# A change to a kernel

A Trainium2 kernel in raw Bass. Each change is traced through the code before it is run; then its result is given, and at the end why.

## The inputs

From the reference program:

~~~python
kernel_name = 'mk_gnn_resnorm_d4_gnn_r8_ae1fa6'
~~~

The reference program's inputs, by name, type and shape:

~~~text
x: float32 [12500, 16]
src: int32 [400000]
dst: int32 [400000]
edge_attr_16: float32 [400000, 16]
edge_type_230: int32 [400000]
edge_type_90: int32 [400000]
edge_weight: float32 [400000]
L0_gnn_W1: float32 [16, 128]
L0_gnn_b1: float32 [128]
L0_gnn_W2: float32 [128, 256]
L0_gnn_b2: float32 [256]
L0_gnn_root: float32 [16, 16]
L1_gnn_W1: float32 [32, 16]
L1_gnn_b1: float32 [32]
L1_gnn_W2: float32 [16, 32]
L1_gnn_b2: float32 [16]
L2_gnn_rel_weight: float32 [230, 16, 16]
L2_gnn_loop_weight: float32 [16, 16]
L2_gnn_rel_emb: float32 [230, 16]
L3_gnn_Ws: float32 [16, 16]
L3_gnn_Wa: float32 [1, 48]
L3_gnn_weight: float32 [30, 16, 16]
L3_gnn_w_comp: float32 [90, 30]
~~~

## The kernel

This version passes the check below. Parts that the changes do not touch are left out, as marked.

~~~python
from contextlib import ExitStack
import numpy as np
import concourse.bass as bass
from concourse import mybir
F32 = mybir.dt.float32
I32 = mybir.dt.int32
BF16 = mybir.dt.bfloat16
F16 = mybir.dt.float16
F32R = mybir.dt.float32r
ALU = mybir.AluOpType
ACT = mybir.ActivationFunctionType
AXX = mybir.AxisListType.X
P = 128
EVENTS = [
    "order_in", "order_psum", "order_known", "sort_counts_in", "sort_tri_in", "sort_tri_psum", "sort_starts",
    "pool_consts", "kb2_clear", "b2_vt", "zeroed", "w_staged", "split_done", "parts1", "parts2", "parts3", "parts4", "dst_used", "same_in", "b2_o",
    "wrel_psum", "wrel_sb", "wvec_psum", "wvec_sb", "tri_in", "tri_psum", "end_ready", "root_t", "root_vt", "root_o",
    "root_used", "cnt_sqrt_in", "cnt_sqrt", "deg_in", "deg_sqrt", "c1_v", "c1_t", "c1_vt", "c1_h", "c1_relu", "c1_o",
    "c1_used", "lp_v", "lp_t", "lp_vt", "lp_o", "lp_used", "log_in", "log_sqrt", "log_rat", "log_ln", "lp_n2",
    "lp_tanh", "agg_n2", "agg_n",
] + ["ln_in", "ln_out", "banks_set"] \
  + ["tab", "strad_in", "strad_out", "strad_used", "out_ready"]
def build_gnn(nc, x, src, dst, attr, type230, type90, weight, w0a, b0a, w0b, b0b, root0,
              w1a, b1a, w1b, b1b, relw, loopw, relemb, Ws, Wa, bases, comp, out):
    N, C = x.shape
    E = src.shape[0]
    HID = w0a.shape[1]
    CC = C * C
# ... lines 29 to 31 left out
    assert C == 16 and HID == P and E % P == 0
    TILES = E // P
    CH = 25
    NCH = TILES // CH
    S = 5
    IT = NCH // S
    assert CH * NCH == TILES and S * IT == NCH
    NQ, NJ = 125, 100
    assert NQ * NJ == N
    PAIRS = [(2 * j, min(2, CH - 2 * j)) for j in range((CH + 1) // 2)]
    NPR = len(PAIRS)
    QUADS = [(4 * i, min(4, CH - 4 * i)) for i in range((CH + 3) // 4)]
    NQD = len(QUADS)
    RH = R2 // 2
    assert 2 * RH == R2 and RH <= P
    NF = NJ * C
    BLK = [(8 * C * b, min(8 * C, NF - 8 * C * b)) for b in range((NF + 8 * C - 1) // (8 * C))]
    CW = [17, 16, 16, 17, 32]
    GW = [32, 16, 16, 16, 17]
    GA = [32, 16, 16, 17, 17]
    CI = [16, 0, 0, 17, 16]
    PK = [0, 12, 12, 5, 7]
    NPK = max(PK)
    def first_pick(l):
        return CH - PK[l]
    BK, JR = 5, NJ // 5
    JC = C * JR
    PW = [0, C, C, C, C + 1]
    PCOL = [(w * JR + 1) // 2 * 2 for w in PW]
    GRP = [(0, 3), (3, 3), (6, 3), (9, 3)]
    RGRP = [[], [], [], [(0, 3), (3, 2)], [(0, 2), (2, 2), (4, 2), (6, 1)]]
    NPG = [len(g) for g in RGRP]
    NGR = len(GRP)
    HALF = [(0, 12), (12, CH - 12)]
    NCOL = NPK
    PRIOR = [3, 3, 2, 2, 5]
    PICKED = [1, 2, 3, 4]
    RPK = max(PK[3:])
    assert max(n * PW[l] * JR for l in (3, 4) for _, n in RGRP[l]) <= 1600
    LOADS = [2, 2, 2, 1, 2]
    NAT = (CH + 7) // 8
    GROUPS = [[(slice(k, CH, 8), len(range(k, CH, 8))) for k in range(8)], None, None] + [
        [(slice(CH - PK[l] + t, CH - PK[l] + t + n), n) for t, n in RGRP[l]] + [(slice(t, t + n), n) for t, n in QUADS] for l in (3, 4)]
    BANKS = [[(2 * (k % 2), 2) for k in range(8)], None, None, [(0, 3), (4, 2)] + [(4 * (i % 2), 4) for i in range(6)] + [(3, 1)],
             [(0, 2), (2, 2), (4, 2), (6, 1)] + [(2 * (i % 3), 2) for i in range(6)] + [(6, 1)]]
    MATS = [0, 3, 4]
    SB = [25, 25, 25, 25, 15]
    SP_BLOCKS = [[(r, min(SB[l], NJ - r)) for r in range(0, NJ, SB[l])] for l in range(5)]
    CURV, MIN_NORM, BALL_EPS, EPS, LN_EPS = 0.01, 1e-10, 1e-5, 1e-6, 1e-5
    SC = float(np.sqrt(CURV))
    BIG = 1e38
    MAGIC = 1.5 * 2 ** 23
    def mat_base(l):
        return sum(NCH * len(GROUPS[k]) for k in MATS if k < l)
    MFREE = 16
    FLIPS = [1, 3, 4]
    def flip_rounds(l):
        cols = NCOL * NCH if l == 1 else TILES
        blocks = [(P * b, min(P, cols - P * b)) for b in range((cols + P - 1) // P)]
        return [blocks[r:r + 16] for r in range(0, len(blocks), 16)]
    def flip_base(l):
        return sum(len(flip_rounds(k)) for k in FLIPS if k < l)
    def half_of(l, t):
        return int(l == 0 and t % 8 >= 4)
    def gathers(l, s):
        cols = [j for j in range(CH) if not first_pick(l) <= j < first_pick(l) + PK[l]]
        return [[j for j in cols if half_of(l, j) == h] for h in range(2)]
    def ga_base(l, h):
        return [16 * IT * sum(len(gathers(k, s)[h]) for k in range(l)) for s in range(S)]
    def hot_base(l):
        return NCH * (NGR * min(l - 1, 2) + max(l - 3, 0))
    def row_base(l):
        return 16 * IT * (min(l - 1, 2) + 2 * max(l - 3, 0))
    def ld_base(l):
        return 16 * IT * sum(LOADS[:l])
    with ExitStack() as ctx:
        def sb(name, shape, dt=F32):
            return ctx.enter_context(nc.sbuf_tensor(name, shape, dt))
        def sem(name):
            return ctx.enter_context(nc.semaphore(name))
        seg_dram = [nc.dram_tensor(f"running{l}", (E, CW[l]), F32, kind="Internal").ap() for l in range(5)]
        tab_dram = [nc.dram_tensor(f"table{l}", (N, GW[l]), F32, kind="Internal").ap() for l in range(5)]
        RECW = C + 5
        W_WGT, W_SRC, W_T2, W_T3, W_DST = range(C, C + 5)
        sorted_dram = nc.dram_tensor("sorted_edges", (E, RECW), F32, kind="Internal").ap()
        term_dram = nc.dram_tensor("edge_term", (E,), F32, kind="Internal").ap()
        code_dram = nc.dram_tensor("pick_codes", (NCH, NCOL * P), F16, kind="Internal").ap()
        type_dram = [nc.dram_tensor(f"edge_types{l}", (NCH, CH * P), BF16, kind="Internal").ap() for l in (3, 4)]
        cursor_dram = nc.dram_tensor("cursors", (N + P, 1), F32, kind="Internal").ap()
        wrel_dram = nc.dram_tensor("wrel", (C, R3, C), F32, kind="Internal").ap()
        PS = ctx.enter_context(nc.psum_tensor("PS", [P, 8, 512], F32))
        PSF = PS.rearrange("p b n -> p (b n)") if hasattr(PS, "rearrange") else PS[:].rearrange("p b n -> p (b n)")
        idx = sb("idx", [P, S, CH], I32)
        DIST = max(CH * P, BK * NPK * P // 2)
        deep = sb("deep", [P, DIST + S * CH * 17])
        gat = deep[:, DIST:DIST + S * CH * 17].rearrange("p (s n) -> p s n", s=S)
        gat0 = deep[:, DIST + S * CH * 17 - S * CH * 32:DIST + S * CH * 17].rearrange("p (s n) -> p s n", s=S)
        wide = sb("wide", [P, 3 * CH * P // 2])
        att = wide[:, 0:S * CH * C].rearrange("p (s n) -> p s n", s=S)
        rows_b = wide[:, :].bitcast(BF16).rearrange("p (k n) -> p k n", k=3)
        rows_h = wide[:, :].bitcast(F16).rearrange("p (k n) -> p k n", k=3)
        words = wide[:, 0:TILES].bitcast(I32)
        flat_h = wide[:, CH * P:CH * P + (NCOL * NCH + 1) // 2].bitcast(F16)
        flip_b = wide[:, CH * P:CH * P + CH * P // 2].bitcast(BF16)
        term = sb("term", [P, S, CH])
        ws8 = sb("ws8", [P, P])
        termw = sb("termw", [P, 8])
        wgt = sb("wgt", [P, S, CH])
        msg = sb("msg", [P, 3, CH * 32])
        acc = sb("acc", [P, 3, 32 * (CH + 1)])
        mask = sb("mask", [P, 3, 17 * (CH + 1)], BF16)
        same = sb("same", [P, TILES], BF16)
        late = sb("late", [P, max(2 * NF, TILES + 1)])
        dq = late[:, :].bitcast(BF16)[:, 0:TILES]
        dr = late[:, :].bitcast(BF16)[:, TILES + 1:2 * TILES + 1]
        LOOP = late[:, 0:NF]
        Z = late[:, NF:2 * NF]
        ohq = wide[:, 3200:4800].bitcast(BF16)[:, 0:CH * NQ].rearrange("p (t q) -> p t q", q=NQ)
        atT = sb("atT", [P, 512])
        sml = sb("sml", [P, 12, CH])
        HALVES = [0, 0, 0, 2, 1]
        hot = sb("hot", [P, max(BK * NPK * P, max(HALVES[l] * CH * P + BK * PK[l] * P for l in (3, 4)))], F32R)
        poneh = hot[:, 0:BK * NPK * P].rearrange("p (m n) -> p m n", m=BK)
        def type_hots(l):
            return hot[:, 0:HALVES[l] * CH * P].rearrange("p (h n) -> p h n", h=HALVES[l])
        def pick_hots(l):
            c0 = HALVES[l] * CH * P
            return hot[:, c0:c0 + BK * PK[l] * P].rearrange("p (m n) -> p m n", m=BK)
        dst_now = wide[:, 3 * CH * P // 2 - TILES:3 * CH * P // 2]
        tparts = sb("tparts", [P, 2, BK * PCOL[4]], F32R)
        negbank = sb("negbank", [P, BK])
        identh = sb("identh", [P, P], F16)
        unsorted = sb("unsorted", [1, 1], I32)
        rec = sb("rec", [P, RECW])
        recd = sb("recd", [P, 1], I32)
        srt = sb("srt", [P, 12])
        cur = sb("cur", [P, 1])
        curn = sb("curn", [P, 1])
        posi = sb("posi", [P, 1], I32)
        curi = sb("curi", [P, 1], I32)
        ident = sb("ident", [P, P])
        identb = sb("identb", [P, P], BF16)
        tri = sb("tri", [P, P])
        iota_f = sb("iota_f", [P, P])
        negrel = sb("negrel", [P, 2])
        ones_col = sb("ones_col", [P, 1])
        zb = sb("zb", [P, P], BF16)
        onesr = sb("onesr", [P, NJ])
        w0b_sb = sb("w0b_sb", [P, CC])
        b0a_sb = sb("b0a_sb", [P, 1])
        k_root = sb("k_root", [P, P])
        k_b2 = sb("k_b2", [P, P])
        k_loop = sb("k_loop", [P, P])
        k_w1a = sb("k_w1a", [P, 8, H1])
        k_w1b = sb("k_w1b", [P, 4, C])
        b1a_sb = sb("b1a_sb", [P, 1])
        b1b_sb = sb("b1b_sb", [P, C])
        wx_f = sb("wx_f", [P, 2, CC + C])
        wx = sb("wx", [P, 2, 2, CC + C], F32R)
        w3_f = sb("w3_f", [P, CC])
        w3 = sb("w3", [P, 2, CC], F32R)
        compT = sb("compT", [P, R3])
        bas = sb("bas", [P, CC])
        ws_sb = sb("ws_sb", [P, C])
        wa_sb = sb("wa_sb", [P, 3])
        wvec = sb("wvec", [P, 3 * C])
        big1 = deep[:, 0:3200]
        big2 = sb("big2", [P, 3200])
        prod = big2[:, 0:8 * C * 17].rearrange("p (k n) -> p k n", k=2)
        lower, peers = big1[:, 0:P], big1[:, P:2 * P]
        spl_r = big2[:, 0:CC + C]
        dist = big1[:, :].bitcast(BF16).rearrange("p (h n) -> p h n", h=2)
        pdist = deep[:, 0:BK * NPK * P // 2].bitcast(BF16).rearrange("p (m n) -> p m n", m=BK)
        X = sb("X", [P, NF])
        BASE = sb("BASE", [P, NF])
        Y = sb("Y", [P, NF])
        flip_h = Y[:, 0:NCOL * P // 2].bitcast(F16)
        flat_b = Y[:, :].bitcast(BF16)[:, 0:TILES]
        ohr = Y[:, :].bitcast(BF16)[:, 0:CH * NJ].rearrange("p (t r) -> p t r", r=NJ)
        VT0, VT = (t[:, 0:13 * NQ].rearrange("p (b n) -> p b n", n=NQ) for t in (big2, late))
        tabo = sb("tabo", [P, NJ * 17])
        rsel = sb("rsel", [P, NCH * NPK], BF16)
        sel = sb("sel", [P, NPK, JR])
        rdists = [(Z if l == 3 else late).bitcast(BF16)[:, 0:PK[l] * BK * P].rearrange("p (m n) -> p m n", m=BK) for l in (3, 4)]
        rcodes = tabo[:, 0:3 * RPK * P // 2].bitcast(F16).rearrange("p (k n) -> p k n", k=3)
        chosen = big2[:, 0:6 * JC].rearrange("p (g t c r) -> p g t c r", g=2, t=3, r=JR)
        rprod = big2[:, 0:3200].rearrange("p (k n) -> p k n", k=2)
        w0blk = tabo[:, 0:8 * HID].rearrange("p (k h) -> p k h", h=HID)
        hsb = big2[:, 8 * C * 17:8 * C * 17 + 8 * P].rearrange("p (k n) -> p k n", k=2)
        nxt = sb("nxt", [P, 1], I32)
        nsc = sb("nsc", [P, 8])
        ohqL = sb("ohqL", [P, NQ])
        ohrL = sb("ohrL", [P, NJ])
        cnt = sb("cnt", [P, NJ])
        has = sb("has", [P, NJ])
        isq = sb("isq", [P, NJ])
        dis = sb("dis", [P, NJ])
        endi = sb("endi", [P, NJ], I32)
        na = sb("na", [P, 16, NJ])
        loaded = [sem(f"loaded{s}") for s in range(S)]
        att_in = [sem(f"att_in{s}") for s in range(S)]
        gathered = [[sem(f"gathered{h}_{s}") for s in range(S)] for h in range(2)]
        stored = [sem(f"stored{s}") for s in range(S)]
        chunks_done = sem("chunks_done")
        masked = sem("masked")
        scanned = sem("scanned")
# ... lines 238 to 250 left out
        norm2, tanhs = sem("norm2"), sem("tanhs")
        poneh_ready = sem("poneh_ready")
        picks, picks_free = sem("picks"), sem("picks_free")
        wld, wrl, sld, b2ld = sem("wld"), sem("wrl"), sem("sld"), sem("b2ld")
# ... lines 255 to 263 left out
        def e_view(a, k0):
            return a.rearrange("(p t) -> p t", p=P)[:, bass.ds(k0, CH)]
        def gatv(s, l):
            return (gat if l else gat0)[:, s, 0:CH * GA[l]].rearrange("p (t c) -> p t c", c=GA[l])
        def matv(l, j, n):
            K, b = CI[l], BANKS[l][j][0]
            if j < NPG[l]:
                return PS[:, b:b + n, 0:PW[l] * JR].rearrange("p t (c r) -> p t c r", r=JR)
            if l == 3:
                return PS[:, b:b + n, 0:C * K].rearrange("p t (o i) -> p t o i", i=K)
            return PSF[:, 512 * b:512 * b + n * CC].rearrange("p (t o i) -> p t o i", t=n, i=K)
        HOME = [0, 1, 0, 1, 2]
        def msgv(s, l):
            return msg[:, HOME[s], 0:CH * CW[l]].rearrange("p (t c) -> p t c", c=CW[l])
        def accv(s, l):
            return acc[:, HOME[s], 0:CW[l] * (CH + 1)].rearrange("p (c t) -> p t c", t=CH + 1)
        MASK_BANK = [[None] * 5, [3, 7, 3, 7, None], [3, 7, 3, 7, None], [None] * 5, [7] * 5]
        FLATC = [17, 16, 16, 17, 16]
        def mask_flat(l, s):
            n, b = FLATC[l] * (CH + 1), MASK_BANK[l][s]
            return mask[:, HOME[s], 0:n] if b is None else PS[:, b, 0:n]
        def maskv(l, s):
            return mask_flat(l, s).rearrange("p (c t) -> p c t", t=CH + 1)
        def chunk_wgt(l, s):
            b = MASK_BANK[l][s]
            return wgt[:, s, :] if b is None else PS[:, b, 420:420 + CH]
        def iota_jr(l, s):
            b = MASK_BANK[l][s] if l in (1, 2) else None
            return iota_f[:, 0:JR] if b is None else PS[:, b, 512 - JR:512]
        fac_ps = PS[:, 7, 420:420 + CH]
        def nodes(a, w=C):
            return a.rearrange("p (r c) -> p r c", c=w)
        def bc_c(a, w=C):
            return a.unsqueeze(2).to_broadcast([a.shape[0], a.shape[1], w])
        def bc_r(a, n):
            return a.unsqueeze(1).to_broadcast([a.shape[0], n, a.shape[1]])
# ... lines 300 to 303 left out
        def _(sp):
            def load_dst(of):
                for to, frm in ((big2[:, 0:TILES].bitcast(I32), of), (nxt[0:P - 1, :], of[1:P, 0:1]),
                                (nxt[P - 1:P, :], of[P - 1:P, TILES - 1:TILES])):
                    sp.dma_start(to, frm, allow_slow_non_contiguous=True).then_inc(dld, 16)
# ... lines 309 to 317 left out
            def w(to, of):
                sp.dma_start(to, of, allow_slow_non_contiguous=True).then_inc(wld, 16)
                n_w[0] += 1
# ... lines 321 to 368 left out
            def attributes(it, s):
                k0 = it * (S * CH) + CH * s
                to = att[:, s, :].rearrange("p (t c) -> p t c", c=C)
                with sp.If(resort):
                    sp.dma_start(to, rect[:, bass.ds(k0, CH), 0:C]).then_inc(att_in[s], 16)
                with sp.Else():
                    sp.dma_start(to, attr.rearrange("(p t) c -> p t c", p=P)[:, bass.ds(k0, CH), :]).then_inc(att_in[s], 16)
            def store(l, it, s):
                k0 = it * (S * CH) + CH * s
                if l == 0:
                    sp.wait_ge(term_ready, it * S + (s + 2))
                    sp.dma_start(e_view(term_dram, k0), term[:, s, :]).then_inc(term_st[s], 16)
                sp.wait_ge(chunks_done, it * S + (NCH * l + s + 1 + S))
                sp.dma_start(seg_dram[l].rearrange("(p t) c -> p t c", p=P)[:, bass.ds(k0, CH), :],
                             msgv(s, l)).then_inc(stored[s], 16)
            LAG = 3
            def spread_rows(l, it, s):
                sp.wait_ge(rows_used, it * S + ((l - 1) * NCH + s + 1 + S - PRIOR[s]))
                if l >= 3:
                    c0, w = (NPK - PK[l]) * P, PK[l] * P
                    sp.dma_start(rcodes[:, HOME[s], 0:w],
                                 code_dram[bass.ds(it * S + s, 1), c0:c0 + w].rearrange("a n -> (a n)").partition_broadcast(P)
                                 ).then_inc(rows_in[s], 16)
                n = NCOL * P if l <= 2 else CH * P
                of = code_dram if l <= 2 else type_dram[l - 3]
                sp.dma_start((rows_h if l <= 2 else rows_b)[:, HOME[s], 0:n],
                             of[bass.ds(it * S + s, 1), :].rearrange("a n -> (a n)").partition_broadcast(P)
                             ).then_inc(rows_in[s], 16)
# ... lines 397 to 412 left out
            def table(i, of):
                sp.wait_ge(ev["tab"], i + 1)
                sp.dma_start(tab_dram[i].rearrange("(q r) c -> q (r c)", q=NQ), of).then_inc(tab_st, 16)
# ... lines 416 to 491 left out
        def _(pool):
# ... lines 493 to 495 left out
            pool.iota(negrel[:, :], [[-RH, 2]], base=0, channel_multiplier=-1, allow_small_or_imprecise_dtypes=True)
            pool.iota(negbank[:, :], [[-P, BK]], base=0, channel_multiplier=-1, allow_small_or_imprecise_dtypes=True)
            pool.drain()
            pool.affine_select(ident[:, :], ident[:, :], [[-1, P]], ALU.not_equal, 1.0, base=0, channel_multiplier=1)
# ... lines 500 to 535 left out
            for l in range(5):
# ... lines 537 to 548 left out
                pool.wait_ge(ev["end_ready"], 1)
                v = big1[:, 0:NJ * CW[l]].rearrange("p (r c) -> p r c", c=CW[l])
                for j in range(NJ):
                    pool.indirect_dma_start(v[:, j, :], None, seg_dram[l][:, :],
# ... lines 553 to 555 left out
        def _(pe):
            def transposes(of, ready):
                for b, (c0, n) in enumerate(BLK):
                    last = pe.transpose(PS[0:n, 4 + b // 4, (b % 4) * P:(b % 4) * P + NQ],
                                        of[0:NQ, c0:c0 + n], ident[0:NQ, 0:NQ])
                last.then_inc(ready, 1)
            def node_product(kron, done, of=VT):
                for b, (c0, n) in enumerate(BLK):
                    last = pe.matmul(PSF[0:NQ, c0:c0 + n], of[0:n, b, :], kron[0:n, 0:n], start=True, stop=True)
                last.then_inc(done, 1)
            def straddle(l):
                pe.wait_ge(ev["strad_in"], l + 1)
                for b, (r0, n) in enumerate(SP_BLOCKS[l]):
                    last = pe.matmul(PS[0:NQ, b, 0:n * CW[l]], ohqL[:, :], big2[:, r0 * CW[l]:(r0 + n) * CW[l]],
                                     start=True, stop=True)
                last.then_inc(ev["strad_out"], 1)
# ... lines 572 to 577 left out
            pe.wait_ge(ev["order_in"], 1)
            pe.matmul(PS[0:1, 0, 0:1], nsc[:, 3:4], ones_col[:, 0:1], start=True, stop=True).then_inc(ev["order_psum"], 1)
            pe.wait_ge(ev["order_known"], 1)
            resort = pe.value_load(unsorted[0:1, 0:1])
# ... lines 582 to 606 left out
            def mats_wait(l, m, it, j):
                n, (b, w) = len(BANKS[l]), BANKS[l][j]
                ago = next(d for d in range(1, n + 1) if BANKS[l][j - d][0] < b + w and b < sum(BANKS[l][j - d]))
                pe.wait_ge(mats_free, it * (S * n) + (m + MFREE + j - ago + 1))
            NG0 = len(GROUPS[0])
            with pe.Fori(0, IT) as it:
                def turn_attributes(s):
                    pe.wait_ge(att_in[s], it * 16 + 16)
                    for b in range(4):
                        n = min(8 * C, CH * C - 8 * C * b)
                        last = pe.transpose(PS[0:n, 6, b * P:b * P + P], att[:, s, 8 * C * b:8 * C * b + n], ident[:, :])
                    last.then_inc(at_psum, 1)
# ... lines 619 to 623 left out
                    def hidden(k):
                        n = P * GROUPS[0][k][1]
                        pe.matmul(PS[:, 4 + k % 2, 0:n], w0blk[:, k, :], atT[:, 0:n], start=True, stop=True).then_inc(h_psum, 1)
# ... lines 627 to 656 left out
            def flip(l):
                of, one = (flat_h, identh) if l == 1 else (flat_b, identb)
                pe.wait_ge(flat_ready, FLIPS.index(l) + 1)
                for r, blocks in enumerate(flip_rounds(l)):
                    if r:
                        pe.wait_ge(flip_sb, flip_base(l) + r)
                    for b, (c0, n) in enumerate(blocks):
                        last = pe.matmul(PS[0:n, 4 + b // 4, b % 4 * P:b % 4 * P + P], of[:, c0:c0 + n], one[:, :],
                                         start=True, stop=True)
                    last.then_inc(flip_psum, 1)
            def pick_pass(l):
                y = PICKED.index(l)
                pe.wait_ge(ev[f"parts{l}"], 1)
                with pe.Fori(0, IT) as it:
                    for s in range(S):
                        for i, (t0, n) in enumerate(GRP):
                            pe.wait_ge(poneh_ready, it * (S * NGR) + (NGR * (y * NCH + s) + i + 1))
                            back = i - 1 if i >= 2 else max(k for k in range(NGR) if k % 2 == i) + 1 - NGR
                            pe.wait_ge(picks_free, it * (S * NGR) + (NGR * (y * NCH + s) + NGR + back))
                            for u in range(n):
                                o = PS[:, 4 * (i % 2) + u, 0:JC]
                                c = slice((t0 + u) * P, (t0 + u) * P + P)
                                for m in range(BK):
                                    for k in range(2):
                                        last = pe.matmul(o, poneh[0:NQ, m, c], tparts[0:NQ, k, m * JC:m * JC + JC],
                                                         start=m == 0 and k == 0, stop=m == BK - 1 and k == 1)
                            last.then_inc(picks, 1)
            flip(1)
# ... lines 685 to 712 left out
            node_product(k_loop, ev["lp_o"])
            pe.wait_ge(ev["lp_used"], 1)
            def relation_pass(l):
                halves = 2 if l == 3 else 1
                K = RH if l == 3 else R3
                tab = wx if l == 3 else w3
                c0 = mat_base(l)
                o0 = (MATS.index(l) - 1) * NCH * 2
                parts = [(h, k) for h in range(halves) for k in range(2)]
                ng, pg, pc = len(GROUPS[l]), NPG[l], PCOL[l]
                pe.wait_ge(ev[f"parts{l}"], 1)
                with pe.Fori(0, IT) as it:
                    for s in range(S):
                        pe.wait_ge(poneh_ready, it * S + (hot_base(l) + s + 1))
                        for i, (t0, n) in enumerate(RGRP[l]):
                            mats_wait(l, c0 + ng * s, it, i)
                            for u in range(n):
                                o = PS[:, BANKS[l][i][0] + u, 0:pc]
                                c = slice((t0 + u) * P, (t0 + u) * P + P)
                                for m in range(BK):
                                    for k in range(2):
                                        last = pe.matmul(o, pick_hots(l)[0:NQ, m, c], tparts[0:NQ, k, m * pc:m * pc + pc],
                                                         start=m == 0 and k == 0, stop=m == BK - 1 and k == 1)
                            last.then_inc(mats, 1)
                        for i, (t0, n) in enumerate(QUADS):
                            for b, (h0, _) in enumerate(HALF):
                                if t0 == h0:
                                    pe.wait_ge(oneh_ready, it * (S * 2) + (o0 + 2 * s + b + 1))
                            mats_wait(l, c0 + ng * s, it, pg + i)
                            for u in range(n):
                                b = BANKS[l][pg + i][0]
                                o = PS[:, b + u, 0:CC + C] if l == 3 else \
                                    PS[:, b + u // 2, (u % 2) * CC:(u % 2) * CC + CC]
                                for z, (h, k) in enumerate(parts):
                                    rhs = tab[0:K, k, h, :] if l == 3 else tab[0:K, k, :]
                                    last = pe.matmul(o, type_hots(l)[0:K, h, (t0 + u) * P:(t0 + u) * P + P], rhs,
                                                     start=z == 0, stop=z == len(parts) - 1)
                            last.then_inc(mats, 1)
            pe.wait_ge(ev["split_done"], 1)
            relation_pass(3)
            straddle(3)
            flip(4)
            pe.wait_ge(ev["strad_used"], 4)
            relation_pass(4)
            straddle(4)
        @block.scalar
        def _(act):
            act.wait_ge(ev["w_staged"], 1)
            act.wait_ge(ev["zeroed"], 1)
            def run_mask(l, it, s):
                if l == 4:
                    act.wait_ge(scanned, it * S + (NCH + s))
                else:
                    act.wait_ge(chunks_done, it * S + (NCH * l + s + S - 1))
                if l in (1, 2) and MASK_BANK[l][s] is not None:
                    act.sem_inc(act_steps, 1)
                    act.wait_ge(loaded[s], it * (16 * LOADS[l]) + (ld_base(l) + 16 * LOADS[l]))
                    act.copy(chunk_wgt(l, s), wgt[:, s, :])
                act.activation(maskv(l, s)[:, :, 1:CH + 1], bc_r(same[:, bass.ds(it * (S * CH) + CH * s, CH)], FLATC[l]),
                               ACT.Identity).then_inc(masked, 1)
            act.wait_ge(ev["same_in"], 1)
            with act.Fori(0, IT) as it:
                for s in range(S):
# ... lines 776 to 779 left out
                    for k, (_, n) in enumerate(GROUPS[0]):
                        act.wait_ge(h_psum, it * (S * len(GROUPS[0])) + (len(GROUPS[0]) * s + k + 1))
                        if k == 0:
                            act.wait_ge(term_st[s], it * 16 + 16)
                            act.copy(term[:, s, :], PS[:, 6, 0:CH]).then_inc(term_ready, 1)
                        act.activation(hsb[:, k % 2, 0:n * P], PS[:, 4 + k % 2, 0:n * P], ACT.Relu,
                                       bias=b0a_sb[:, 0:1]).then_inc(h_sb, 1)
            def root_of(wait, to, of, done, n=1):
                act.wait_ge(ev[wait], n)
                act.activation(to, of, ACT.Sqrt).then_inc(ev[done], 1)
            def flip(l):
                to = flip_h if l == 1 else flip_b
                for r, blocks in enumerate(flip_rounds(l)):
                    act.wait_ge(flip_psum, flip_base(l) + r + 1)
                    for b in range(0, len(blocks), 4):
                        c0, n = blocks[b][0], sum(k == P for _, k in blocks[b:b + 4]) * P
                        if n:
                            last = act.copy(to[:, c0:c0 + n], PS[:, 4 + b // 4, 0:n])
                    b, (c0, n) = len(blocks) - 1, blocks[-1]
                    if n < P:
                        last = act.copy(to[0:n, c0:c0 + P], PS[0:n, 4 + b // 4, b % 4 * P:b % 4 * P + P])
                    last.then_inc(flip_sb, 1)
            root_of("cnt_sqrt_in", na[0:NQ, 1, :], na[0:NQ, 0, :], "cnt_sqrt")
# ... lines 803 to 805 left out
            def pick_digits(l):
                y = PICKED.index(l)
                act.wait_ge(ev["banks_set"], l)
                with act.Fori(0, IT) as it:
                    for s in range(S):
                        act.wait_ge(rows_in[s], it * 16 + (row_base(l) + 16))
                        run_mask(l, it, s)
                        code = rows_h[:, HOME[s], :]
                        for m in range(BK):
                            last = act.activation(pdist[:, m, :], code[:, 0:NPK * P], ACT.Abs, bias=negbank[:, m:m + 1])
                        last.then_inc(rows_used, 1)
                        act.drain()
                        for i, (t0, n) in enumerate(GRP):
                            act.wait_ge(picks, it * (S * NGR) + (NGR * (y * NCH + s) + i + 1))
                            c = slice(t0 * P, t0 * P + n * P)
                            act.activation(poneh[:, :, c], pdist[:, :, c], ACT.Relu, bias=ones_col[:, 0:1],
                                           scale=-1.0).then_inc(poneh_ready, 1)
                        act.drain()
            pick_digits(1)
            act.wait_ge(ev["c1_h"], 1)
            h1T = big2[:, 0:NJ // 4 * NQ].rearrange("p (q n) -> p q n", n=NQ)
            for b in range(7):
                n = min(4, NJ // 4 - 4 * b)
                last = act.activation(h1T[:, 4 * b:4 * b + n, :],
                                      PS[:, b, 0:n * P].rearrange("p (q n) -> p q n", n=P)[:, :, 0:NQ],
                                      ACT.Relu, bias=b1a_sb[:, 0:1])
            last.then_inc(ev["c1_relu"], 1)
            pick_digits(2)
            flip(3)
            root_of("ln_in", na[0:NQ, 3, :], na[0:NQ, 2, :], "ln_out", 2)
            root_of("log_in", na[0:NQ, 1, :], na[0:NQ, 0, :], "log_sqrt")
            act.wait_ge(ev["log_rat"], 1)
            act.activation(na[0:NQ, 4, :], na[0:NQ, 3, :], ACT.Ln).then_inc(ev["log_ln"], 1)
            act.wait_ge(ev["lp_n2"], 1)
            act.activation(na[0:NQ, 1, :], na[0:NQ, 0, :], ACT.Sqrt)
            act.drain()
            act.activation(na[0:NQ, 2, :], na[0:NQ, 1, :], ACT.Tanh, scale=SC).then_inc(ev["lp_tanh"], 1)
            def norms(n):
                act.wait_ge(norm2, n)
                act.activation(sml[:, 2, :], sml[:, 1, :], ACT.Sqrt)
                act.drain()
                act.activation(sml[:, 3, :], sml[:, 2, :], ACT.Tanh, scale=SC).then_inc(tanhs, 1)
            def running_out(l, it, s):
                act.wait_ge(scanned, it * S + (NCH * (l - 3) + s + 1))
                act.wait_ge(stored[(2, 3, 0, 1, 4)[s]], it * 16 + 16 * (IT * l + 1 + (s in (2, 3))))
                act.copy(msgv(s, l), accv(s, l)[:, 1:CH + 1, :]).then_inc(chunks_done, 1)
            def one_hots(l, it, s, peeled):
                o0, ng = mat_base(l), len(GROUPS[l])
                halves = 2 if l == 3 else 1
                w = PK[l] * P
                rdist, rhot, oneh = rdists[l - 3], pick_hots(l), type_hots(l)
                act.wait_ge(rows_in[s], it * 32 + (row_base(l) + 32))
                for m in range(BK):
                    act.activation(rdist[:, m, :], rcodes[:, HOME[s], 0:w], ACT.Abs, bias=negbank[:, m:m + 1])
                for h in range(halves):
                    last = act.activation(dist[:, h, :], rows_b[:, HOME[s], :], ACT.Abs, bias=negrel[:, h:h + 1])
                last.then_inc(rows_used, 1)
                act.drain()
                act.wait_ge(mats, it * (S * ng) + (o0 + ng * s - ng + NPG[l]))
                act.activation(rhot, rdist, ACT.Relu, bias=ones_col[:, 0:1], scale=-1.0).then_inc(poneh_ready, 1)
                for b, (t0, n) in enumerate(HALF):
                    if b == 1 and l == 3:
                        if s >= 2:
                            running_out(3, it, s - 2)
                        elif not peeled:
                            running_out(3, it - 1, s + S - 2)
                        if s or not peeled:
                            norms(it * S + s)
                    act.wait_ge(mats, it * (S * ng) + (o0 + ng * s - ng + (NPG[l] + 3, ng)[b]))
                    c = slice(t0 * P, t0 * P + n * P)
                    act.activation(oneh[:, 0:halves, c], dist[:, 0:halves, c], ACT.Relu,
                                   bias=ones_col[:, 0:1], scale=-1.0).then_inc(oneh_ready, 1)
                if l == 4 and s:
                    running_out(4, it, s - 1)
                elif l == 4 and not peeled:
                    running_out(4, it - 1, S - 1)
                run_mask(l, it, s)
                act.drain()
            for s in range(S):
                one_hots(3, 0, s, peeled=True)
            with act.Fori(1, IT) as it:
# ... lines 887 to 903 left out
        def _(dve):
            Q = slice(0, NQ)
            def then(ins):
                dve.drain()
                return ins
# ... lines 909 to 911 left out
            for t in (tabo, k_root, k_loop, k_w1a, k_w1b, msg, zb, atT):
                dve.memset(t[:], 0.0)
            dve.memset(ones_col[:], 1.0)
            dve.memset(onesr[:], 1.0)
            dve.memset(mask[:], 0.0)
# ... lines 917 to 930 left out
            def turned(t, vt, to=VT):
                dve.wait_ge(ev[t], 1)
                dve.tensor_copy(to[:, 0:12, :].rearrange("p (b q) n -> p b q n", q=4),
                                PS[:, 4:7, :].rearrange("p b (q n) -> p b q n", q=4)[:, :, :, 0:NQ])
                n = BLK[12][1]
                dve.tensor_copy(to[0:n, 12, :], PS[0:n, 7, 0:NQ]).then_inc(ev[vt], 1)
            turned("root_t", "b2_vt")
            D = dst_now
            T = big2[:, 0:TILES]
            def take_dst():
                then(dve.tensor_copy(D, T.bitcast(I32)))
                then(dve.tensor_copy(nsc[:, 2:3], nxt[:, :]))
# ... lines 943 to 1025 left out
            def split(to, n, p0=0, p1=P):
                r = spl_r[p0:p1, 0:n]
                then(dve.tensor_copy(to[0], r))
                then(dve.tensor_tensor(to[1], r, to[0].bitcast(F32), ALU.subtract))
            def turned_pairs(a):
                return a.rearrange("p (i o) -> p o i", i=C)
            def pairs(a):
                return a.rearrange("p (o i) -> p o i", i=C)
# ... lines 1034 to 1054 left out
            def sums_free(l, it, s):
                dve.wait_ge(chunks_done, it * S + (S + NCH * l + s + 1 - PRIOR[s]))
            def message_free(l, it, s):
                dve.wait_ge(stored[(2, 3, 0, 1, 4)[s]], it * 16 + 16 * (IT * l + 1 + (s in (2, 3))))
            def scans(l, it, s):
                W = CW[l]
                if l in (0, 3):
                    dve.wait_ge(masked, it * S + (NCH * l + s + 1))
                n = FLATC[l] * (CH + 1)
                for c0 in range(0, W * (CH + 1), n):
                    a = acc[:, HOME[s], c0:c0 + n]
                    last = dve.tensor_tensor_scan(a, mask_flat(l, s), a, 0.0, ALU.mult, ALU.add)
                if l >= 3:
# ... lines 1068 to 1075 left out
            def chunk_in(l, it, s):
                dve.drain()
                dve.wait_ge(loaded[s], it * (16 * LOADS[l]) + (ld_base(l) + 16 * LOADS[l]))
            def columns_in(l, it, s, h):
                n = 16 * len(gathers(l, s)[h])
                dve.wait_ge(gathered[h][s], it * n + (ga_base(l, h)[s] + n))
            def nodes_of_bank(l, it, s, iota):
                n = PK[l]
                r = rsel[:, bass.ds(it * (S * NPK) + (NPK * s + NPK - n), n)]
                then(dve.tensor_tensor(sel[:, 0:n], bc_r(iota, n), bc_c(r, JR), ALU.is_equal))
                dve.drain()
            def matrices(l, it, s, col, amid=None):
                c0, groups = mat_base(l), GROUPS[l]
                g, m = gatv(s, l), msgv(s, l) if l == 3 else accv(s, l)[:, 1:CH + 1, :]
                K = CI[l]
                pg = NPG[l]
                def products(j):
                    n = groups[j][1]
                    if j < pg:
                        return rprod[:, j % 2, 0:n * PW[l] * JR].rearrange("p (t c r) -> p t c r", t=n, r=JR)
                    if pg:
                        return rprod[:, j % 2, 0:n * C * K].rearrange("p (t o i) -> p t o i", t=n, i=K)
                    return prod[:, j % 2, 0:n * C * K].rearrange("p (t o i) -> p t o i", t=n, i=K)
                def reduce(j):
                    to = g[:, groups[j][0], 0:PW[l]] if j < pg else m[:, groups[j][0], col:col + C]
                    dve.tensor_reduce(to, products(j), AXX, ALU.add)
                for j, (tiles, n) in enumerate(groups):
# ... lines 1103 to 1108 left out
                    if l == 3 and j == pg + 1:
                        message_free(l, it, s)
                    dve.wait_ge(mats, it * (S * len(groups)) + (c0 + len(groups) * s + j + 1))
                    if j < pg:
                        t0 = RGRP[l][j][0]
                        xs = sel[:, t0:t0 + n].unsqueeze(2).to_broadcast([P, n, PW[l], JR])
                    else:
                        xs = g[:, tiles, 0:K].unsqueeze(2).to_broadcast([P, n, C, K])
# ... lines 1117 to 1123 left out
            def pick_codes():
                nk = NCH * NPK
                f = Y[:, 0:nk].rearrange("p (k t) -> p k t", t=NPK)
                g = late[:, 0:nk].rearrange("p (k t) -> p k t", t=NPK)
                h = late[:, nk:2 * nk].rearrange("p (k t) -> p k t", t=NPK)
                codes = flat_h[:, 0:nk].rearrange("p (k t) -> p k t", t=NPK)
                def whole(to, of, d):
                    then(dve.tensor_scalar(to, of, 1.0 / d, 0.5 / d - 0.5, ALU.mult, ALU.add))
                    then(dve.tensor_scalar(to, to, MAGIC, None, ALU.add))
                    then(dve.tensor_scalar(to, to, -MAGIC, None, ALU.add))
                dve.wait_ge(sld, 16)
                then(dve.tensor_copy(f, words.rearrange("p (k t) -> p k t", t=CH)[:, :, CH - NPK:CH]))
                whole(g, f, NJ)
                then(dve.scalar_tensor_tensor(f, g, -float(NJ), f, ALU.mult, ALU.add))
                whole(h, f, JR)
                then(dve.scalar_tensor_tensor(codes, h, float(P), g, ALU.mult, ALU.add))
                dve.scalar_tensor_tensor(rsel[:, :].rearrange("p (k t) -> p k t", t=NPK), h, -float(JR), f, ALU.mult, ALU.add)
                dve.drain()
                dve.sem_inc(flat_ready, 1)
                dve.wait_ge(flip_st, 32)
            def flat_types(l):
                dve.wait_ge(sld, 16 * FLIPS.index(l) + 16)
                then(dve.tensor_copy(flat_b, words))
                dve.drain()
                dve.sem_inc(flat_ready, 1)
                dve.wait_ge(flip_psum, flip_base(l) + len(flip_rounds(l)))
# ... lines 1150 to 1154 left out
                    def one_hots(j):
                        k = bass.ds(it * (S * CH) + CH * s, CH)
                        if j == 3:
                            dve.wait_ge(hist_done, it * S + (s + 1))
                            dve.tensor_tensor(ohq[:, :, :], bc_r(iota_ps[:, 0:NQ], CH), bc_c(dq[:, k], NQ), ALU.is_equal)
                            dve.tensor_tensor(ohr[:, :, :], bc_r(iota_ps[:, 0:NJ], CH), bc_c(dr[:, k], NJ),
                                              ALU.is_equal).then_inc(ohr_built, 1)
# ... lines 1162 to 1171 left out
            then(dve.tensor_scalar(na[Q, 0, :], na[Q, 0, :], nsc[Q, 1:2], -1.0, ALU.add, ALU.add))
            then(dve.tensor_scalar(na[Q, 0, :], na[Q, 0, :], 0.0, None, ALU.max))
            dve.tensor_copy(endi[Q, :], na[Q, 0, :]).then_inc(ev["end_ready"], 1)
            dve.tensor_scalar(has[Q, :], cnt[Q, :], 1.0, None, ALU.min)
            dve.drain()
            then(dve.tensor_scalar(na[Q, 0, :], cnt[Q, :], 1.0, None, ALU.max))
            dve.sem_inc(ev["cnt_sqrt_in"], 1)
            dve.wait_ge(ev["cnt_sqrt"], 1)
            then(dve.reciprocal(isq[Q, :], na[Q, 1, :]))
            def segment(l):
                tail = msgv(S - 1, l)[:, CH - 1, :]
                W = CW[l]
# ... lines 1184 to 1191 left out
                if l in (2, 3):
                    flat_types(l + 1)
                v = big1[Q, 0:NJ * W].rearrange("p (r c) -> p r c", c=W)
                dve.wait_ge(node_rows, 16 * NJ * (l + 1))
                then(dve.tensor_tensor(v, v, bc_c(has[Q, :], W), ALU.mult))
                dve.wait_ge(ev["strad_out"], l + 1)
                for b, (r0, n) in enumerate(SP_BLOCKS[l]):
                    o = big1[Q, r0 * W:(r0 + n) * W]
                    dve.tensor_tensor(o, o, PS[0:NQ, b, 0:n * W], ALU.add)
                dve.drain()
# ... lines 1202 to 1218 left out
            dve.tensor_scalar(na[Q, 6, :], na[Q, 5, :], 0.0, None, ALU.is_gt)
            then(dve.tensor_scalar(na[Q, 0, :], na[Q, 5, :], 1e-37, None, ALU.max))
            dve.sem_inc(ev["deg_in"], 1)
            dve.wait_ge(ev["deg_sqrt"], 1)
# ... lines 1223 to 1226 left out
            def table_parts(l):
                w, n = PW[l], PCOL[l]
                k = w * JR
                r = big2[Q, 0:BK * n]
                for m in range(BK):
                    dve.tensor_copy(r[:, m * n:m * n + k].rearrange("p (c r) -> p c r", c=w),
                                    tabo[Q, m * k:m * k + k].rearrange("p (r c) -> p c r", c=w))
                dve.drain()
                then(dve.tensor_copy(tparts[Q, 0, 0:BK * n], r))
                then(dve.tensor_tensor(tparts[Q, 1, 0:BK * n], r, tparts[Q, 0, 0:BK * n].bitcast(F32), ALU.subtract))
                dve.sem_inc(ev[f"parts{l}"], 1)
            def gcn_pass(l):
                n = PK[l]
                y = PICKED.index(l)
                for s in range(2):
                    dve.memset(maskv(l, s)[:, :, 0], 0.0)
                    dve.tensor_copy(iota_jr(l, s), iota_f[:, 0:JR])
                dve.drain()
                dve.sem_inc(ev["banks_set"], 1)
                def pick_sum(s, i):
                    t0, w = GRP[i]
                    return dve.tensor_reduce(gatv(s, l)[:, CH - n + t0:CH - n + t0 + w, :], chosen[:, i % 2, 0:w], AXX, ALU.add)
                with dve.Fori(0, IT) as it:
                    for s in range(S):
                        chunk_in(l, it, s)
                        dve.wait_ge(masked, it * S + (NCH * l + s + 1))
                        nodes_of_bank(l, it, s, iota_jr(l, s))
                        for i, (t0, w) in enumerate(GRP):
                            dve.wait_ge(picks, it * (S * NGR) + (NGR * (y * NCH + s) + NGR + i + 1))
                            b = 4 * (i % 2)
# ... lines 1257 to 1289 left out
            def norm2_of(xv):
                then(dve.tensor_tensor(nodes(Y[Q, :]), xv, xv, ALU.mult))
                then(dve.tensor_reduce(na[Q, 7, :], nodes(Y[Q, :]), AXX, ALU.add))
                then(dve.tensor_scalar(na[Q, 0, :], na[Q, 7, :], MIN_NORM, None, ALU.max))
# ... lines 1294 to 1359 left out
            def hyper_chunk(it, s, amid):
                mv = msgv(s, 3)[:, :, 0:C]
                sq = prod[:, 0, 0:CH * C].rearrange("p (t c) -> p t c", c=C)
                chunk_in(3, it, s)
                nodes_of_bank(3, it, s, iota_jr(3, s))
                matrices(3, it, s, 0, amid)
                then(dve.tensor_tensor(sq, mv, mv, ALU.mult))
                then(dve.tensor_reduce(sml[:, 0, :], sq, AXX, ALU.add))
                dve.tensor_scalar(sml[:, 1, :], sml[:, 0, :], MIN_NORM, None, ALU.max).then_inc(norm2, 1)
            for s in range(S):
                hyper_chunk(0, s, (lambda j, s=s: finish(0, s - 1, j)) if s else None)
# ... lines 1371 to 1385 left out
            G = BASE
# ... lines 1387 to 1430 left out
                    def whole_term(i):
                        if i == 1:
                            dve.wait_ge(masked, it * S + (NCH * 4 + s + 1))
                            dve.tensor_tensor(fac_ps, term[:, s, :], gatv(s, 4)[:, :, C], ALU.add)
# ... lines 1435 to 1443 left out
_INS = ["x", "src", "dst", "edge_attr_16", "edge_type_230", "edge_type_90", "edge_weight",
# ... lines 1445 to 1448 left out
def kernel(**inputs):
# ... lines 1450 to 1455 left out
    for name in _INS:
        a = _np.ascontiguousarray(inputs[name])
        arrays[f"in_{name}"] = a
        args.append(nc.dram_tensor(f"in_{name}", a.shape, _mybir.dt.from_np(a.dtype), kind="ExternalInput").ap())
    o = nc.dram_tensor("out_x", inputs["x"].shape, _mybir.dt.float32, kind="ExternalOutput").ap()
# ... lines 1461 to 1464 left out
~~~

## The check

Each version is built for the chip and then run in the instruction-level simulator with its race detector on. The run must end, and the outputs must be finite and agree with the reference within bounds. A version can fail by a data race, a semaphore race, a deadlock, NaN or inf, wrong values, a read of memory that it has not written, or a refusal by the build. The simulator fills memory that was never written with NaN and refuses most reads of bytes that still belong to an earlier tile. The race detector takes semaphore waits and drains, with what follows from them, as order. Queue order serves between TensorE's matmuls and transposes, except in the row-tile case below; on another engine it does not order a compute instruction's write after an earlier compute instruction's read, whatever the distance. It also counts as data races, when nothing orders them, two engines on one PSUM bank and 32-partition quadrant, reads included; two matmuls from different row tiles of one tiling mode into one bank and quadrant; and two Pool instructions in which different Q7 cores both read or both write the same 16 partitions, the cores being counted from each operand's start partition. A wait on an engine's compute instruction covers its earlier compute instructions. Most reads of SBUF or PSUM bytes last written under another tensor's name are refused, padding included.

## Change 1, to the kernel above

~~~diff
--- before.py
+++ after.py
@@ -50,16 +50,16 @@
     GW = [32, 16, 16, 16, 17]
     GA = [32, 16, 16, 17, 17]
     CI = [16, 0, 0, 17, 16]
-    PK = [0, 12, 12, 5, 7]
+    PK = [0, 11, 11, 4, 5]
     NPK = max(PK)
     def first_pick(l):
         return CH - PK[l]
-    BK, JR = 5, NJ // 5
+    BK, JR = 4, NJ // 4
     JC = C * JR
     PW = [0, C, C, C, C + 1]
     PCOL = [(w * JR + 1) // 2 * 2 for w in PW]
-    GRP = [(0, 3), (3, 3), (6, 3), (9, 3)]
-    RGRP = [[], [], [], [(0, 3), (3, 2)], [(0, 2), (2, 2), (4, 2), (6, 1)]]
+    GRP = [(0, 3), (3, 3), (6, 3), (9, 2)]
+    RGRP = [[], [], [], [(0, 4)], [(0, 3), (3, 2)]]
     NPG = [len(g) for g in RGRP]
     NGR = len(GRP)
     HALF = [(0, 12), (12, CH - 12)]
@@ -72,8 +72,8 @@
     NAT = (CH + 7) // 8
     GROUPS = [[(slice(k, CH, 8), len(range(k, CH, 8))) for k in range(8)], None, None] + [
         [(slice(CH - PK[l] + t, CH - PK[l] + t + n), n) for t, n in RGRP[l]] + [(slice(t, t + n), n) for t, n in QUADS] for l in (3, 4)]
-    BANKS = [[(2 * (k % 2), 2) for k in range(8)], None, None, [(0, 3), (4, 2)] + [(4 * (i % 2), 4) for i in range(6)] + [(3, 1)],
-             [(0, 2), (2, 2), (4, 2), (6, 1)] + [(2 * (i % 3), 2) for i in range(6)] + [(6, 1)]]
+    BANKS = [[(2 * (k % 2), 2) for k in range(8)], None, None, [(4, 4)] + [(4 * (i % 2), 4) for i in range(6)] + [(3, 1)],
+             [(0, 3), (3, 2), (5, 2), (0, 2), (2, 2), (4, 2), (6, 2), (3, 2), (7, 1)]]
     MATS = [0, 3, 4]
     SB = [25, 25, 25, 25, 15]
     SP_BLOCKS = [[(r, min(SB[l], NJ - r)) for r in range(0, NJ, SB[l])] for l in range(5)]
@@ -122,10 +122,9 @@
         PS = ctx.enter_context(nc.psum_tensor("PS", [P, 8, 512], F32))
         PSF = PS.rearrange("p b n -> p (b n)") if hasattr(PS, "rearrange") else PS[:].rearrange("p b n -> p (b n)")
         idx = sb("idx", [P, S, CH], I32)
-        DIST = max(CH * P, BK * NPK * P // 2)
-        deep = sb("deep", [P, DIST + S * CH * 17])
-        gat = deep[:, DIST:DIST + S * CH * 17].rearrange("p (s n) -> p s n", s=S)
-        gat0 = deep[:, DIST + S * CH * 17 - S * CH * 32:DIST + S * CH * 17].rearrange("p (s n) -> p s n", s=S)
+        deep = sb("deep", [P, 3200 + S * CH * 17])
+        gat = deep[:, 3200:3200 + S * CH * 17].rearrange("p (s n) -> p s n", s=S)
+        gat0 = deep[:, 3200 + S * CH * 17 - S * CH * 32:3200 + S * CH * 17].rearrange("p (s n) -> p s n", s=S)
         wide = sb("wide", [P, 3 * CH * P // 2])
         att = wide[:, 0:S * CH * C].rearrange("p (s n) -> p s n", s=S)
         rows_b = wide[:, :].bitcast(BF16).rearrange("p (k n) -> p k n", k=3)
@@ -149,14 +148,9 @@
         ohq = wide[:, 3200:4800].bitcast(BF16)[:, 0:CH * NQ].rearrange("p (t q) -> p t q", q=NQ)
         atT = sb("atT", [P, 512])
         sml = sb("sml", [P, 12, CH])
-        HALVES = [0, 0, 0, 2, 1]
-        hot = sb("hot", [P, max(BK * NPK * P, max(HALVES[l] * CH * P + BK * PK[l] * P for l in (3, 4)))], F32R)
+        hot = sb("hot", [P, 2 * CH * P], F32R)
         poneh = hot[:, 0:BK * NPK * P].rearrange("p (m n) -> p m n", m=BK)
-        def type_hots(l):
-            return hot[:, 0:HALVES[l] * CH * P].rearrange("p (h n) -> p h n", h=HALVES[l])
-        def pick_hots(l):
-            c0 = HALVES[l] * CH * P
-            return hot[:, c0:c0 + BK * PK[l] * P].rearrange("p (m n) -> p m n", m=BK)
+        oneh = hot[:, :].rearrange("p (h n) -> p h n", h=2)
         dst_now = wide[:, 3 * CH * P // 2 - TILES:3 * CH * P // 2]
         tparts = sb("tparts", [P, 2, BK * PCOL[4]], F32R)
         negbank = sb("negbank", [P, BK])
@@ -201,7 +195,7 @@
         lower, peers = big1[:, 0:P], big1[:, P:2 * P]
         spl_r = big2[:, 0:CC + C]
         dist = big1[:, :].bitcast(BF16).rearrange("p (h n) -> p h n", h=2)
-        pdist = deep[:, 0:BK * NPK * P // 2].bitcast(BF16).rearrange("p (m n) -> p m n", m=BK)
+        pdist = big1[:, 0:BK * NPK * P // 2].bitcast(BF16).rearrange("p (m n) -> p m n", m=BK)
         X = sb("X", [P, NF])
         BASE = sb("BASE", [P, NF])
         Y = sb("Y", [P, NF])
@@ -212,7 +206,8 @@
         tabo = sb("tabo", [P, NJ * 17])
         rsel = sb("rsel", [P, NCH * NPK], BF16)
         sel = sb("sel", [P, NPK, JR])
-        rdists = [(Z if l == 3 else late).bitcast(BF16)[:, 0:PK[l] * BK * P].rearrange("p (m n) -> p m n", m=BK) for l in (3, 4)]
+        rhot = sb("rhot", [P, BK, RPK * P], F32R)
+        rdist = Z.bitcast(BF16)[:, 0:RPK * BK * P].rearrange("p (m n) -> p m n", m=BK)
         rcodes = tabo[:, 0:3 * RPK * P // 2].bitcast(F16).rearrange("p (k n) -> p k n", k=3)
         chosen = big2[:, 0:6 * JC].rearrange("p (g t c r) -> p g t c r", g=2, t=3, r=JR)
         rprod = big2[:, 0:3200].rearrange("p (k n) -> p k n", k=2)
@@ -731,7 +726,7 @@
                                 c = slice((t0 + u) * P, (t0 + u) * P + P)
                                 for m in range(BK):
                                     for k in range(2):
-                                        last = pe.matmul(o, pick_hots(l)[0:NQ, m, c], tparts[0:NQ, k, m * pc:m * pc + pc],
+                                        last = pe.matmul(o, rhot[0:NQ, m, c], tparts[0:NQ, k, m * pc:m * pc + pc],
                                                          start=m == 0 and k == 0, stop=m == BK - 1 and k == 1)
                             last.then_inc(mats, 1)
                         for i, (t0, n) in enumerate(QUADS):
@@ -745,7 +740,7 @@
                                     PS[:, b + u // 2, (u % 2) * CC:(u % 2) * CC + CC]
                                 for z, (h, k) in enumerate(parts):
                                     rhs = tab[0:K, k, h, :] if l == 3 else tab[0:K, k, :]
-                                    last = pe.matmul(o, type_hots(l)[0:K, h, (t0 + u) * P:(t0 + u) * P + P], rhs,
+                                    last = pe.matmul(o, oneh[0:K, h, (t0 + u) * P:(t0 + u) * P + P], rhs,
                                                      start=z == 0, stop=z == len(parts) - 1)
                             last.then_inc(mats, 1)
             pe.wait_ge(ev["split_done"], 1)
@@ -853,16 +848,15 @@
                 o0, ng = mat_base(l), len(GROUPS[l])
                 halves = 2 if l == 3 else 1
                 w = PK[l] * P
-                rdist, rhot, oneh = rdists[l - 3], pick_hots(l), type_hots(l)
                 act.wait_ge(rows_in[s], it * 32 + (row_base(l) + 32))
                 for m in range(BK):
-                    act.activation(rdist[:, m, :], rcodes[:, HOME[s], 0:w], ACT.Abs, bias=negbank[:, m:m + 1])
+                    act.activation(rdist[:, m, 0:w], rcodes[:, HOME[s], 0:w], ACT.Abs, bias=negbank[:, m:m + 1])
                 for h in range(halves):
                     last = act.activation(dist[:, h, :], rows_b[:, HOME[s], :], ACT.Abs, bias=negrel[:, h:h + 1])
                 last.then_inc(rows_used, 1)
                 act.drain()
                 act.wait_ge(mats, it * (S * ng) + (o0 + ng * s - ng + NPG[l]))
-                act.activation(rhot, rdist, ACT.Relu, bias=ones_col[:, 0:1], scale=-1.0).then_inc(poneh_ready, 1)
+                act.activation(rhot[:, :, 0:w], rdist[:, :, 0:w], ACT.Relu, bias=ones_col[:, 0:1], scale=-1.0).then_inc(poneh_ready, 1)
                 for b, (t0, n) in enumerate(HALF):
                     if b == 1 and l == 3:
                         if s >= 2:
~~~

### Trace

1. The hunks in order.
- Constants: PK = [0, 11, 11, 4, 5], BK 5→4, JR 20→25, JC 400. GRP's last entry is (9, 2). RGRP[3] is one group and RGRP[4] is two.
- BANKS[3] has 8 entries. BANKS[4] has 9 entries and now names banks 6 and 7.
- `deep` starts `gat` at 3200 instead of 3840.
- `hot` is 6400 words, with `poneh` and `oneh` inside it.
- `pdist` is a view of `big1`.
- `rhot` is a new tensor, and `rdist` lies in Z for both layers.
- PE matmuls read `rhot` and `oneh` by name.
- ACT writes `rdist[:, m, 0:w]` and `rhot[:, :, 0:w]`.

2. Sizes.
- `poneh` needs 4·11·128 = 5632 words, within 6400.
- `pdist` needs 2816 words, within 3200.
- `rhot` is 4·640 = 2560 words. `hot` plus `rhot` is 8960, against 9600 before, and `deep` shrinks, so space is not at risk.
- `rdist` needs 2560 bf16, and Z holds 3200.
- `rcodes` needs 960 words of `tabo`.
- The assert gives 4·16·25 = 1600 for layer 3 and 3·17·25 = 1275 for layer 4, so it holds.
- `chosen` needs 2400 words of `big2`, which holds 3200.

3. Codes. With JR = 25, `whole(h, f, JR)` gives 0..3. The largest code is 3·128 + 124 = 508, exact in fp16. `negbank` has four columns for `m in range(BK)`. Near zero the bf16 distance is exact, and Relu(1 − d) turns every larger one into 0. The digits are right.

4. Padding. PCOL[4] = (425 + 1)//2·2 = 426, so `r` gets a pad column per bank that `table_parts` does not write. Is it unwritten memory? `rprod` in layer 3 writes `big2` from 0 to 1599 through its 1600-word pick product, and its second half covers column 1703. Those bytes are finite and carry the name `big2`. The pad product lands in PSUM column 425, while `matv` reads `0:PW[l] * JR` = 0:425. Closed.

5. PSUM in layers 1 and 2. `pick_pass` writes banks 4·(i%2)+u with u ≤ 2, columns 0:400. Banks 3 and 7 hold the mask in 0:416, the weights in 420:445 and the iota in 487:512. No overlap.

6. Layer 3. GROUPS[3] has 1 + 7 = 8 entries, as BANKS[3] does.
- j = 0, banks (4,4): d = 1 is (3,1), whose end 4 is not above 4; d = 2 is (4,4), so ago = 2.
- j = 1, (0,4): d = 1 is disjoint; d = 2 reaches the previous chunk's (3,1).
- j = 7, (3,1): d = 2 is (0,4).
MASK_BANK[3] is None for each s, so the mask is in SBUF and bank 7 is free for matrices.

7. Layer 4 bank list. GROUPS[4] has 2 + 7 = 9 entries. The quad matmul writes `PS[:, b + u // 2, (u % 2) * CC:(u % 2) * CC + CC]`.
- j = 0: banks 0–2; j = 1: banks 3–4; j = 2: banks 5–6; j = 3: 0–1; j = 4: 2–3; j = 5: 4–5.
- j = 6: (6,2); tiles u = 2 and 3 fill bank 7, columns 0:512.
- j = 7: 3–4; j = 8: (7,1), one tile, bank 7 columns 0:256.
The old BANKS[4] never went above bank 6.

8. What lives in bank 7 during layer 4? `MASK_BANK = [..., [7] * 5]` is unchanged, so `mask_flat(4, s)` is `PS[:, 7, 0:416]`, and `fac_ps = PS[:, 7, 420:420 + CH]`. The matmuls of j = 6 cover both ranges on all partitions. They start with `start=z == 0`, so they overwrite. Does a wait know about that? `mats_wait` compares only entries of BANKS[4]. For j = 6, d = 1 (4,2), d = 2 (2,2) and d = 3 (0,2) are disjoint, and d = 4 is (5,2). PE therefore waits only until group 2 of the same chunk is freed.

9. ACT side, chunk s of layer 4. `one_hots` raises `oneh_ready` for half 0, then for half 1, and only afterwards calls `run_mask(l, it, s)`. The activation that writes bank 7 waits for `scanned` at NCH + s, the previous chunk's scan. PE group 6 needs `oneh_ready` of half 1, raised before the mask, and `mats_free` of group 2. No PE wait names `masked`. The only possible path from the mask to group 6 is DVE's `dve.wait_ge(masked, it * S + (NCH * 4 + s + 1))` in `whole_term(1)`, if that comes before group 2 is freed. Its place among the groups is left out, so that pair is not settled by the print.

10. DVE side. `whole_term(1)` writes `fac_ps` in bank 7, and the lines after it are left out. Once DVE frees group 2, PE may start group 6 in bank 7 as soon as `mats_free` and its queue allow, while DVE is on groups 3, 4 and 5 and any step of the term placed among them. A step touching `fac_ps` among those groups would share bank 7 and every quadrant with PE, with nothing ordering the two. If `whole_term(1)` itself comes after group 2 is freed, both its write and the mask activation are unordered against PE. The Trainium skill says a TensorE write together with a VectorE or ScalarE access to one bank and quadrant is a collision, even at disjoint columns.

11. The remaining case: could every access be ordered? Even then the contents are lost. The mask of chunk s must survive until `scans(4, it, s)`, which multiplies by `mask_flat` after the chunk's matrices. Group 6 replaces columns 0:512, and group 8 replaces 0:256, with matrix values. `run_mask` rewrites only `[:, :, 1:CH + 1]`, so column 0 of each row, which must be zero at a row boundary, would also be spoiled. The scan would then give wrong sums. No placement of the hidden lines shown here rescues bank 7.

12. Other places. `rhot` is rewritten after the wait on `mats` at `o0 + ng * s - ng + NPG[l]`, when the previous chunk's pick groups are done. `oneh` waits for NPG + 3 and then ng, which matches HALF. The layer 4 rdist in Z lies inside the range that `late` already gave it. `gat0` now starts at 1325, above `lower` and `peers` at 0:256.

13. Weighing. The fault is certain: layer 4's matrices take bank 7 while the mask and `fac_ps` are there. It shows either as an unordered PSUM bank access (PE against ACT's mask or DVE's factor) or, if the hidden placement orders every pair, as wrong values. A race would be reported as the accesses occur, before any output is compared. PE's only `mats_free` gate for group 6 is group 2's release, with several groups of DVE work still ahead, so a race is the more likely first failure.

Verdict before the run: it fails with a data race (chance of passing: 3 in 100).

### Result

The version failed with a data race.

~~~text
PsumBankConflict: PSUM bank conflict (core 0): PE WRITE(PS) and the earlier Activation WRITE(PS) both use PSUM bank 7, partitions 0-31, and nothing orders them: the earlier instruction is Activation instruction #5619 and engine PE is only synchronized with Activation instructions through #5618.
Prior Instruction I-9649 : ACT Activation wait:S[scanned]>=125 out=[dt.float32@PS_set+3585:[[4096, 128], [26, 16], [1, 25]]] in=[dt.bfloat16@same_set:[[3125, 128], [0, 16], [1, 25]], 0, 1, 0] func=ActivationFunctionType.Identity  update:S[masked]++1
Current Instruction I-8057 :  PE Matmult out=[dt.float32@PS_set+3584:[[4096, 128], [1, 256]]] in=[dt.float32r@w3_set:[[512, 90], [1, 256]], dt.float32r@hot_set+2304:[[6400, 90], [1, 128]]] start_tensor_calc=True stop_tensor_calc=False tile_size=(128, 128) tile_position=(0, 0) 
~~~

## Trying a fix

Steps 7 to 11 found it. Activation #5619, waiting for `scanned` 125, is layer 4's first mask; PE's write at PS+3584 is group 6, tile 18. The repair keeps `BANKS[4]` within banks 0 to 6, so entries `(6, 2)` and `(7, 1)` must move.

~~~diff
--- before.py
+++ after.py
@@ -74,5 +74,5 @@
         [(slice(CH - PK[l] + t, CH - PK[l] + t + n), n) for t, n in RGRP[l]] + [(slice(t, t + n), n) for t, n in QUADS] for l in (3, 4)]
     BANKS = [[(2 * (k % 2), 2) for k in range(8)], None, None, [(4, 4)] + [(4 * (i % 2), 4) for i in range(6)] + [(3, 1)],
-             [(0, 3), (3, 2), (5, 2), (0, 2), (2, 2), (4, 2), (6, 2), (3, 2), (7, 1)]]
+             [(0, 3), (3, 2), (5, 2), (0, 2), (2, 2), (4, 2), (0, 2), (3, 2), (6, 1)]]
     MATS = [0, 3, 4]
     SB = [25, 25, 25, 25, 15]
~~~

No matrix of layer 4 touches bank 7 now. `mats_wait` recomputes from the list: group 6 waits for group 3, group 7 for group 5, group 8 for group 2; the next chunk's first three groups each look back three. The shortest distance, two, also occurs in layer 3. The count stays nine. Remaining risks are the hidden placement of `whole_term` among fewer groups, and later code not yet reached. Chance of passing: 85 in 100.

The patched version passed the check.

The run confirms the cause: with layer 4's groups confined to banks 0 to 6, the conflict is gone and no second fault shows; the patched version was not run on a chip. The patch cures the fault and keeps the rest of the change. It gives up some reuse distance: group 6 looks back three groups instead of four, and groups 0 and 2 three instead of five. No other printed bank list needs mending.

## Why change 1 failed

The rule, in the message and the Trainium skill, is that two engines may not be in one PSUM bank and quadrant unordered. Before the change, layer 4's list ended at bank 6, which left bank 7 to the mask and `fac_ps`. A chip would be harmed: a collision error when the accesses overlap, and the mask's zero column 0 overwritten in any case (not run).

The trace in hindsight. The verdict was right. Steps 7 to 9 decided it. Recounted, one step has a false claim, which did not touch the verdict: step 12 says the layer 4 `rdist` lies inside the range that `late` already gave it. The old view took words 0 to 2239 of `late` (7·5·128 bf16). The new one starts at Z, word 1600, and takes 1280 words, to 2879, so 640 of them are new to it. They are still inside `late` and Z, and the patched version passes with the same view. Steps 9 and 10 left open where `whole_term(1)` falls. The result settles the pair of PE and the mask: nothing orders them. The pair of PE and the DVE write of `fac_ps` stays unnamed. Step 11 leans on the unprinted place of the `scans` call. Its column 0 argument uses the printed `run_mask`, but the lines that zero column 0 for layer 4 are left out, so the print does not show whether it is zeroed again for each chunk.

To carry over. When a list of PSUM banks for matmul groups is rewritten, expand each entry to the last bank its tiles write, and compare it with every fixed resident such as a mask or factor bank. A reuse wait computed from the list alone does not know of those residents.
